# A change to a kernel

A Trainium2 kernel in raw Bass. Each change is traced through the code before it is run; then its result is given, and at the end why.

## The inputs

The reference program's inputs, by name, type and shape:

~~~text
L0_attn_x: float32 [8, 512, 128]
L0_attn_mask: int32 [4, 256]
L0_attn_Wq: float32 [128, 128]
L0_attn_bq: float32 [128]
L0_attn_Wk: float32 [128, 128]
L0_attn_bk: float32 [128]
L0_attn_Wv: float32 [128, 128]
L0_attn_bv: float32 [128]
L0_attn_Wo: float32 [128, 128]
L0_attn_bo: float32 [128]
L0_ffn_sim_matrix: float32 [128, 16]
L0_ffn_gates: float32 [16]
L0_ffn_q_proj: float32 [16, 128, 64]
L0_ffn_k_proj: float32 [16, 128, 64]
L0_ffn_v_proj: float32 [16, 128, 64]
L0_ffn_o_proj: float32 [16, 64, 128]
~~~

## The kernel

This version passes the check below. Parts that the changes do not touch are left out, as marked.

~~~python
from contextlib import ExitStack
import concourse.bass as bass
from concourse import mybir
F32 = mybir.dt.float32
F16 = mybir.dt.float16
BF16 = mybir.dt.bfloat16
ALU = mybir.AluOpType
ACT = mybir.ActivationFunctionType
AX = mybir.AxisListType
P = 128
BIG = 1.0e30
LN_EPS = 1e-5
NORM_EPS = 1e-12
DEN_EPS = 1e-6
def due(count):
    return not isinstance(count, int) or count > 0
class Chain:
    def __init__(self, engine, semaphore, per_pass, index):
        self.engine, self.semaphore, self.n = engine, semaphore, 0
        self.per_pass, self.index = per_pass, index
    def step(self, instruction):
        self.n += 1
        instruction.then_inc(self.semaphore, 1)
        self.engine.wait_ge(self.semaphore, self.index * self.per_pass + self.n)
    def end(self):
        assert self.n == self.per_pass, self.n
def build(nc, x_in, wq_in, bq_in, wk_in, bk_in, wv_in, bv_in, wo_in, bo_in,
          sim_in, gates_in, eq_in, ek_in, ev_in, eo_in, out):
    B, T, D = x_in.shape
    E, _, HD = eq_in.shape
    NT = T // P
    C = 32
    CT = P // C
    NC = T // C
    H, M = 16, 8
    G = 4
    S4 = H // G
    M1 = M + 1
# ... lines 39 to 44 stand in the diff
    ND = NC // DB
    SCALE = float(HD) ** -0.5
    assert D == P and H * M == D and NC == 16 and ND * DB == NC - 1
    ctx = ExitStack()
    with ctx:
        def sb(name, shape, dt=F32):
            return ctx.enter_context(nc.sbuf_tensor(name, shape, dt))
        def sem(name):
            return ctx.enter_context(nc.semaphore(name))
        ident = sb("ident", [P, P])
        ident_bf = sb("ident_bf", [P, P], BF16)
        ones = sb("ones", [P, P])
        future_bf = sb("future_bf", [P, P], BF16)
        past = sb("past", [P, C])
        place_mask = sb("place_mask", [P, S4])
        block_mask = sb("block_mask", [P, VW])
        pair_sel = sb("pair_sel", [P, PAIRS, 2, HD], BF16)
        rank = sb("rank", [P, E])
        half = sb("half", [P, NT])
        neg_half = sb("neg_half", [P, NT])
        half16 = sb("half16", [P, E])
        stage = sb("stage", [P, E, W3])
        w3_hi = sb("w3_hi", [P, E, W3], F16)
        w3_lo = sb("w3_lo", [P, E, W3], F16)
        lin_w = sb("lin_w", [P, 3, D])
        lin_hi = sb("lin_hi", [P, 3, D], F16)
        lin_lo = sb("lin_lo", [P, 3, D], F16)
        wv_raw = sb("wv_raw", [P, D])
        bv_raw = sb("bv_raw", [P, D])
        bv_row = sb("bv_row", [P, D])
# ... lines 75 to 77 left out
        eo = sb("eo", [P, PAIRS, D])
        sim = sb("sim", [P, E])
        sim_sq = sb("sim_sq", [P, E])
        sim_r = sb("sim_r", [P, 4, E])
        sim_hi = sb("sim_hi", [P, E], F16)
        sim_lo = sb("sim_lo", [P, E], F16)
        gates = sb("gates", [P, E])
        sig = sb("sig", [P, 3, E])
        sigmoid = sb("sigmoid", [P, E])
# ... lines 87 to 96 left out
        logit = sb("logit", [P, 2, NT, E])
        gmax = sb("gmax", [P, 8, NT])
        gate_sb = sb("gate_sb", [P, 11, NT, E])
        gexp = sb("gexp", [P, NT, E])
        rw = sb("rw", [P, NT, E])
        rw_prev = sb("rw_prev", [P, NT, E])
# ... lines 103 to 111 left out
        q_groups = sb("q_groups", [P, NC, G, C])
        k_places = sb("k_places", [P, NC, S4, C])
        k_chunks = sb("k_chunks", [P, CT, NT, D])
        v_ones = sb("v_ones", [P, NT, S4, G, M1])
        v_blocks = sb("v_blocks", [P, NC, S4, G, M1])
        scores = sb("scores", [P, NT, CT * G * C])
# ... lines 118 to 122 left out
        q_halves = sb("q_halves", [P, T], F16)
        k_high = sb("k_high", [P, T], F16)
        k_low = sb("k_low", [P, T], F16)
        smax = sb("smax", [P, NT])
        neg_max = sb("neg_max", [P, NT])
        ssum = sb("ssum", [P, NT])
        srec = sb("srec", [P, NT])
        probs = sb("probs", [P, NT, T])
        probs_t = sb("probs_t", [P, NT, T])
        attn_t = sb("attn_t", [P, T])
        rwo = sb("rwo", [P, 2, NT, E])
        rwo_parts = sb("rwo_parts", [P, NT, P], BF16)
        rwo_t = sb("rwo_t", [P, T], BF16)
        mixed = sb("mixed", [P, 2, T])
        x_res = sb("x_res", [P, NT, D])
        res = sb("res", [P, NT, D])
        out_sb = sb("out_sb", [P, NT, D])
        y_ps = [ctx.enter_context(nc.psum_tensor(f"y_ps{n}", [P, 2, 256], F32)) for n in range(2)]
        out_ps = ctx.enter_context(nc.psum_tensor("out_ps", [P, NT, D], F32))
        g_ps = [ctx.enter_context(nc.psum_tensor(f"g_ps{n}", [P, 512], F32)) for n in range(5)]
        next_hi, next_lo = xt_next[:, 0, :], xt_next[:, 1, :]
        xt_hi, xt_lo = xt_now[:, 0, :], xt_now[:, 1, :]
        y_view = [t[:, :, :].rearrange("p a b -> p (a b)")[:, 0:2 * W3] for t in y_ps]
        gate_loaded = sem("gate_loaded")
        experts_loaded = sem("experts_loaded")
        lin_loaded = sem("lin_loaded")
        out_w_loaded = sem("out_w_loaded")
        filled = sem("filled")
# ... lines 151 to 156 stand in the diff
        sim_ready = sem("sim_ready")
        lin_ready = sem("lin_ready")
        w3_ready = sem("w3_ready")
        sim_norm_read = sem("sim_norm_read")
        sim_root = sem("sim_root")
        gates_exp = sem("gates_exp")
        x_loaded = sem("x_loaded")
        stats_step = sem("stats_step")
        row_stats_ready = sem("row_stats_ready")
        var_ready = sem("var_ready")
        rstd_ready = sem("rstd_ready")
        norm_sq_ready = sem("norm_sq_ready")
        norm_ready = sem("norm_ready")
        xn_ready = sem("xn_ready")
        xt_ready = sem("xt_ready")
        xt_hi_ready = sem("xt_hi_ready")
        xt_lo_ready = sem("xt_lo_ready")
        xt_moved = sem("xt_moved")
        logits_ready = sem("logits_ready")
        logits_read = sem("logits_read")
        gate_step = sem("gate_step")
        gate_arg_ready = sem("gate_arg_ready")
        gate_exp_ready = sem("gate_exp_ready")
        rw_ready = sem("rw_ready")
        rw_kept = sem("rw_kept")
        y_ready = [sem("y_ready_v"), sem("y_ready_s")]
        y_added_v = sem("y_added_v")
        y_scaled_s = sem("y_scaled_s")
# ... lines 185 to 234 left out
                with engine.Fori(2, B - 1) as b:
                    body(b, True, True)
                body(B - 1, True, False)
            return run
        def x_of(b):
            return x_in[b].rearrange("(i p) d -> p i d", p=P)
        def out_of(b):
            return out[b].rearrange("(i p) d -> p i d", p=P)
        block = ctx.enter_context(nc.Block())
        @block.sync
        def _(sp):
            sp.dma_start(x[:, :, :], x_of(0)).then_inc(x_loaded, 16)
            sp.dma_start(sim[:, :], sim_in).then_inc(gate_loaded, 16)
            sp.dma_start(gates[:, :], gates_in.partition_broadcast(P)).then_inc(gate_loaded, 16)
            for n, w in enumerate((eq_in, ek_in, ev_in)):
                sp.dma_start(stage[:, :, n * HD:(n + 1) * HD],
                             w.rearrange("e c d -> c e d")).then_inc(experts_loaded, 16)
            sp.dma_start(eo[:, :, :], eo_in.rearrange("(p u) d c -> (u d) p c", u=2))\
              .then_inc(out_w_loaded, 16)
            sp.dma_start(wo[:, :], wo_in).then_inc(out_w_loaded, 16)
            sp.dma_start(bo_row[:, :], bo_in.partition_broadcast(P)).then_inc(out_w_loaded, 16)
            def body(b, attn, norm):
                if norm:
                    sp.wait_ge(xn_ready, (b + 1) * NT)
                    sp.dma_start(x[:, :, :], x_of(b + 1)).then_inc(x_loaded, 16)
                if attn:
                    if due(b - 1):
                        sp.wait_ge(res_ready, b - 1)
                    sp.dma_start(x_res[:, :, :], x_of(b - 1)).then_inc(xr_loaded, 16)
                if due(b * NT):
                    sp.wait_ge(la_ready, b * NT)
                sp.wait_ge(v_ready, b + 1)
                for s in range(S4):
                    for j in range(CT):
                        sp.dma_start(v_blocks[C * s:C * s + C, j:NC:CT, s, :, :],
                                     v_ones[C * j:C * j + C, :, s, :, :]).then_inc(v_spread, 16)
                if attn:
                    if due(b):
                        sp.wait_ge(out_ready, b)
                    sp.dma_start(out_of(b - 1), out_sb[:, :, :]).then_inc(out_stored, 16)
            passes(body)(sp)
            sp.wait_ge(res_ready, B - 1)
            sp.dma_start(x_res[:, :, :], x_of(B - 1)).then_inc(xr_loaded, 16)
            sp.wait_ge(out_ready, B)
            sp.dma_start(out_of(B - 1), out_sb[:, :, :]).then_inc(out_stored, 16)
            sp.wait_ge(out_stored, 16 * B)
        @block.gpsimd
        def _(pool):
            g = nc.gpsimd
            g.memset(ident[:, :], 0.0).then_inc(filled, 1)
            g.memset(ones[:, :], 1.0)
            g.memset(half[:, :], 0.5)
            g.memset(half16[:, :], 0.5)
            g.memset(neg_half[:, :], -0.5).then_inc(filled, 1)
            pool.wait_ge(filled, 2)
            g.affine_select(out=ident[:, :], in_=ident[:, :], compare_op=ALU.not_equal,
                            fill=1.0, base=0, pattern=[[-1, P]], channel_multiplier=1)\
             .then_inc(ident_ready, 1)
            def norm_powers(n):
                pool.wait_ge(var_ready, n + 1)
                if due(n * NT):
                    pool.wait_ge(xn_ready, n * NT)
# ... lines 297 to 308 left out
            def y_add(b, first, last):
                for n in range(first, last):
                    i, p = n // PAIRS, n % PAIRS
# ... lines 312 to 314 left out
                    pool.wait_ge(y_scaled_s, (b * NT * (PAIRS // 2) + i * (PAIRS // 2) + p // 2 + 1) * 2)
# ... lines 316 to 319 left out
            def y_finish(b, i):
                pool.wait_ge(y_added_s, b * NT * ADDS + (i + 1) * ADDS)
                pool.wait_ge(y_added_v, (b * NT + i + 1) * PAIRS)
# ... lines 323 to 326 left out
                pool.wait_ge(y_summed, b * NT + i + 1)
                if due(b):
                    pool.wait_ge(attn_ready, b)
                if due(b):
                    pool.wait_ge(qk_tr_ready, b)
                odd, even = (y_sum[:, i, u, :].rearrange("p (n d) -> p n d", d=HD).unsqueeze(2)
                             .broadcast_to([P, 3, 2, HD]) for u in range(2))
                g.tensor_tensor(qkv[:, i, :, :, :], odd, even, ALU.add).then_inc(qkv_ready, 1)
            def place_k(b):
                pool.wait_ge(k_ready, b + 1)
                if due(b * NT):
                    pool.wait_ge(score_ready, b * NT)
                for s in range(2, S4):
                    g.tensor_tensor(k_places[:, :, s, :], k_t[:, :].rearrange("p (c t) -> p c t", t=C),
                                    place_mask[:, s:s + 1].unsqueeze(2).broadcast_to([P, NC, C]), ALU.mult)\
                     .then_inc(k_places_ready, 1)
            def state_add(b, first, last):
                for c in range(first, last):
                    pool.wait_ge(d_masked, b * ND + c // DB + 1)
                    if c == 0:
                        if due(b * NT):
                            pool.wait_ge(la_ready, b * NT)
                    else:
                        if due(b * (NC - 1) + c):
                            pool.wait_ge(state_ready, b * (NC - 1) + c)
                    g.tensor_tensor(state[:, c + 1, :], state[:, c, :], d_state[:, c, :], ALU.add)\
                     .then_inc(state_ready, 1)
            norm_powers(0)
# ... lines 355 to 371 stand in the diff
            for s in range(S4):
                rows = slice(C * s, C * s + C)
                consts.step(g.affine_select(out=past[rows, :], in_=past[rows, :], compare_op=ALU.is_ge,
# ... lines 375 to 388 stand in the diff
                                            pattern=[[-2, PAIRS], [-1, 2], [0, HD]],
                                            channel_multiplier=1))
            consts.end()
            g.memset(y_sum[:, 0, 0, 0:1], 0.0).then_inc(const_ready, 1)
            def body(b, attn, norm):
                place_k(b)
                y_add(b, 0, 8)
                if attn:
                    residual(b - 1)
                y_add(b, 8, 12)
                state_add(b, 0, 3)
                y_add(b, 12, 16)
                state_add(b, 3, 6)
                if norm:
                    norm_powers(b + 1)
                state_add(b, 6, 9)
                y_add(b, 16, 20)
                state_add(b, 9, 12)
                y_add(b, 20, 22)
                state_add(b, 12, 15)
                y_add(b, 22, 24)
                y_finish(b, 0)
                y_add(b, 24, 28)
                y_finish(b, 1)
                y_add(b, 28, 30)
                y_finish(b, 2)
                y_add(b, 30, 32)
                y_finish(b, 3)
# ... lines 417 to 419 left out
        def _(act):
            a_ = nc.scalar
# ... lines 422 to 426 left out
            act.dma_start(bv_raw[:, :], bv_in.partition_broadcast(P)).then_inc(lin_loaded, 16)
            act.wait_ge(gate_loaded, 16 * 2)
            a_.activation(sig[:, 0, :], gates[:, :], ACT.Exp, scale=-1.0).then_inc(gates_exp, 1)
            def xt_high(n):
# ... lines 431 to 435 left out
                a_.activation(next_hi, g_ps[4][:, :], ACT.Copy).then_inc(xt_hi_ready, 1)
            def gate_exp(n):
                act.wait_ge(gate_arg_ready, n + 1)
                a_.activation(gexp[:, :, :], gate_sb[:, 10, :, :], ACT.Exp).then_inc(gate_exp_ready, 1)
            def y_scale(b, first, last):
                for n in range(first, last):
                    i, p = n // PAIRS, n % PAIRS
# ... lines 443 to 453 left out
                    for u in range(2):
                        dst = acc_s[:, i, u, :] if p == 1 else y_tmp[:, count % TMP, u, :]
                        a_.activation(dst, y_view[1][:, u * W3:(u + 1) * W3], ACT.Copy,
                                      scale=rw[:, i, 2 * p + u:2 * p + u + 1]).then_inc(y_scaled_s, 1)
            def elu_pieces(b):
                for n in range(2):
# ... lines 460 to 462 left out
                    a_.activation(elu_e[:, n, :], g_ps[2 + n][:, :], ACT.Exp, bias=bqk[:, n:n + 1])\
                      .then_inc(elu_parts, 1)
                    a_.activation(elu_r[:, n, :], g_ps[2 + n][:, :], ACT.Relu, bias=bqk[:, n:n + 1])\
                      .then_inc(elu_parts, 1)
            def group_q(b, first, last):
# ... lines 468 to 470 left out
                for g in range(first, last):
                    rows = slice(C * g, C * g + C)
                    a_.activation(q_groups[rows, :, g, :],
                                  q_t[rows, :].rearrange("p (c t) -> p c t", t=C), ACT.Copy)\
                      .then_inc(q_groups_ready, 1)
            def chunk_k(b, first, last):
# ... lines 477 to 479 left out
                for j in range(first, last):
                    rows = slice(C * j, C * j + C)
                    a_.activation(k_chunks[rows, j, :, :],
                                  g_ps[2][rows, :].rearrange("p (i f) -> p i f", f=D), ACT.Copy)\
                      .then_inc(k_chunks_ready, 1)
            def soft_exp(a, i):
# ... lines 486 to 491 left out
                a_.activation(probs[:, i, 0:n], g_ps[i % 2][:, 0:n], ACT.Exp, bias=neg_max[:, i:i + 1],
                              scale=SCALE, accum_out=ssum[:, i:i + 1]).then_inc(probs_ready, 1)
            def probs_out(a, i):
                act.wait_ge(probs_tr_ready, a * NT + i + 1)
                if due(a):
                    act.wait_ge(attn_ready, a)
                a_.activation(probs_t[:, 0:i + 1, i * P:(i + 1) * P],
                              g_ps[i % 2][:, 0:(i + 1) * P].rearrange("p (k q) -> p k q", q=P), ACT.Copy)\
                  .then_inc(probs_t_ready, 1)
            def qk_high(a):
                act.wait_ge(qk_tr_ready, a + 1)
                if due(a):
                    act.wait_ge(s_ready, a * NT)
                a_.activation(q_halves[:, :], g_ps[0][:, :], ACT.Copy).then_inc(qk_high_ready, 1)
                a_.activation(k_high[:, :], g_ps[1][:, :], ACT.Copy).then_inc(qk_high_ready, 1)
            def attn_out(a):
                act.wait_ge(attn_ready, a + 1)
                if due(a):
                    act.wait_ge(mixed_ready, a * PAIRS)
                a_.activation(attn_t[:, :], g_ps[0][:, :], ACT.Copy).then_inc(attn_t_ready, 1)
                act.wait_ge(rwo_tr_ready, a + 1)
                if due(a):
                    act.wait_ge(rwb_ready, a * PAIRS)
                a_.activation(rwo_t[:, :], g_ps[1].bitcast(BF16)[:, 0:T], ACT.Copy)\
                  .then_inc(rwo_t_ready, 1)
            def val_out(b):
                act.wait_ge(val_tr_ready, b + 1)
                if due(b):
                    act.wait_ge(wo_added, b)
# ... lines 521 to 530 stand in the diff
                if attn:
                    qk_high(b - 1)
                y_scale(b, 2, 4)
                group_q(b, 0, 2)
                y_scale(b, 4, 6)
                group_q(b, 2, 4)
                if attn:
                    soft_exp(b - 1, 0)
                chunk_k(b, 0, 2)
                if attn:
                    soft_exp(b - 1, 1)
                y_scale(b, 6, 8)
                chunk_k(b, 2, 4)
                if attn:
                    soft_exp(b - 1, 2)
                y_scale(b, 8, 10)
                if attn:
                    soft_exp(b - 1, 3)
                y_scale(b, 10, 12)
                if attn:
                    probs_out(b - 1, 0)
                y_scale(b, 12, 14)
                if attn:
                    probs_out(b - 1, 1)
                y_scale(b, 14, 16)
                if attn:
                    probs_out(b - 1, 2)
                    probs_out(b - 1, 3)
# ... lines 559 to 579 left out
        def _(dve):
# ... lines 581 to 585 left out
            def variance(n):
                st = Chain(dve, stats_step, STATS, n)
# ... lines 588 to 594 left out
            def normalise(n, st):
# ... lines 596 to 598 left out
                v.tensor_scalar(nrm[:, 1, :], nrm[:, 4, :], float(D), None, ALU.mult)\
# ... lines 600 to 602 left out
                for i in range(NT):
                    v.tensor_scalar(xn[:, i, :], x[:, i, :], mv[:, i, 0:1], rstd[:, i:i + 1],
                                    ALU.subtract, ALU.mult).then_inc(xn_ready, 1)
# ... lines 606 to 610 left out
            def xt_low(n):
                dve.wait_ge(xt_hi_ready, n + 1)
                v.tensor_tensor(next_lo, g_ps[4][:, :], next_hi, ALU.subtract).then_inc(xt_lo_ready, 1)
            def xt_move(n):
                dve.wait_ge(xt_lo_ready, n + 1)
                if due(n * YN // 2):
                    dve.wait_ge(y_ready[0], n * YN // 2)
                if due(n * YN // 2):
                    dve.wait_ge(y_ready[1], n * YN // 2)
                v.tensor_copy(xt_now[:, :, :], xt_next[:, :, :]).then_inc(xt_moved, 1)
            GATES = 19
            def over_e(t):
                return t.unsqueeze(2).broadcast_to([P, NT, E])
            def over_i(t):
                return t.unsqueeze(1).broadcast_to([P, NT, E])
# ... lines 626 to 630 left out
            def gate_logits(n):
                st = Chain(dve, gate_step, GATES, n)
                dve.wait_ge(logits_ready, n + 1)
                v.tensor_tensor(logit[:, 0, :, :], g_ps[2][:, 0:NT * E].rearrange("p (i e) -> p i e", e=E),
                                over_e(nrm[:, 3, :]), ALU.mult).then_inc(logits_read, 1)
                dve.wait_ge(logits_read, n + 1)
                st.step(v.tensor_tensor(logits, logit[:, 0, :, :], over_i(sigmoid[:, :]), ALU.subtract))
                st.step(v.tensor_reduce(top, logits, AX.X, ALU.max))
                st.step(v.tensor_scalar(top_relu, top, 0.0, None, ALU.max))
                v.scalar_tensor_tensor(out=gate_sb[:, 10, :, :], in0=logits, scalar=0.0, in1=over_e(top_relu),
                                       op0=ALU.max, op1=ALU.subtract).then_inc(gate_arg_ready, 1)
                return st
            def gate_first(st):
                st.step(v.tensor_tensor(below, logits, over_e(top), ALU.subtract))
                st.step(v.scalar_tensor_tensor(out=ranked, in0=below, scalar=0.0, in1=over_i(rank[:, :]),
                                               op0=ALU.is_ge, op1=ALU.mult))
                st.step(v.tensor_reduce(top_rank, ranked, AX.X, ALU.max))
                st.step(v.tensor_tensor(first, ranked, over_e(top_rank), ALU.is_ge))
            def gate_second(st):
# ... lines 650 to 652 left out
                st.step(v.tensor_tensor(below2, rest, over_e(second), ALU.subtract))
                st.step(v.scalar_tensor_tensor(out=ranked2, in0=below2, scalar=0.0, in1=over_i(rank[:, :]),
                                               op0=ALU.is_ge, op1=ALU.mult))
            def gate_active(n, st):
                st.step(v.tensor_reduce(second_rank, ranked2, AX.X, ALU.max))
                st.step(v.tensor_tensor(both, ranked2, over_e(second_rank), ALU.is_ge))
# ... lines 659 to 676 left out
            def y_add(b, first, last):
                for n in range(first, last):
                    i, p = n // PAIRS, n % PAIRS
# ... lines 680 to 698 left out
            def values(b):
# ... lines 700 to 704 left out
                v.tensor_tensor(v_ones[:, :, :, :, 0:M].rearrange("p i s g m -> p (i s g) m"),
                                g_ps[4][:, :].rearrange("p (a m) -> p a m", m=M),
                                bv_row[:, :].unsqueeze(1).broadcast_to([P, NT, D]), ALU.add)\
                 .then_inc(v_ready, 1)
            def elu(b, first, last):
                for n in range(first, last):
                    dst, ready = ((q_t, q_ready), (k_t, k_ready))[n]
                    dve.wait_ge(elu_parts, b * 4 + 2 * n + 2)
                    if n == 0:
                        if due(b * NT):
                            dve.wait_ge(la_ready, b * NT)
                        if due(b * G):
                            dve.wait_ge(q_groups_ready, b * G)
                    else:
                        if due(b):
                            dve.wait_ge(k_tok_ready, b)
                        if due(b * S4):
                            dve.wait_ge(k_places_ready, b * S4)
                    v.scalar_tensor_tensor(out=dst[:, :], in0=elu_e[:, n, :], scalar=1.0, in1=elu_r[:, n, :],
                                           op0=ALU.min, op1=ALU.add).then_inc(ready, 1)
            def place_k(b):
# ... lines 726 to 728 left out
                for s in range(2):
                    v.tensor_scalar(k_places[:, :, s, :], k_t[:, :].rearrange("p (c t) -> p c t", t=C),
                                    place_mask[:, s:s + 1], None, ALU.mult).then_inc(k_places_ready, 1)
            def mask_scores(b, i):
# ... lines 733 to 735 left out
                v.tensor_tensor(scores[:, i, :].rearrange("p (a q) -> p a q", q=C),
                                g_ps[3 + i % 2][:, :].rearrange("p (a q) -> p a q", q=C),
                                past[:, :].unsqueeze(1).broadcast_to([P, CT * G, C]), ALU.mult)\
# ... lines 739 to 747 left out
            def la_values(b, n):
                st = Chain(dve, den_step, 2, b * 2 + n)
# ... lines 750 to 753 left out
                st.step(v.tensor_scalar(den[:, n, 0, :].unsqueeze(2), o[:, :, M:M1], DEN_EPS, None, ALU.add))
                st.step(v.reciprocal(den[:, n, 1, :], den[:, n, 0, :]))
                v.tensor_tensor(val[:, 2 * n:2 * n + 2, :].rearrange("p i (a m) -> p (i a) m", m=M),
                                o[:, :, 0:M], den[:, n, 1, :].unsqueeze(2).broadcast_to([P, 2 * H, M]),
                                ALU.mult).then_inc(val_ready, 1)
            def qk_low(a):
                dve.wait_ge(qk_high_ready, 2 * a + 1)
                v.tensor_tensor(q_halves[HD:P, :], g_ps[0][HD:P, :], q_halves[HD:P, :], ALU.subtract)\
                 .then_inc(qk_low_ready, 1)
                dve.wait_ge(qk_high_ready, 2 * a + 2)
                v.tensor_tensor(k_low[:, :], g_ps[1][:, :], k_high[:, :], ALU.subtract)\
# ... lines 765 to 773 left out
                    dve.wait_ge(probs_ready, a * NT)
                v.tensor_scalar(neg_max[:, i:i + 1], smax[:, i:i + 1], -SCALE, None, ALU.mult)\
                 .then_inc(neg_max_ready, 1)
            def output_weights(a):
                st = Chain(dve, rwo_step, 5, a)
                dve.wait_ge(probs_ready, (a + 1) * NT)
                dve.wait_ge(rw_kept, a + 1)
                if due(a):
                    dve.wait_ge(rwo_tr_ready, a)
                st.step(v.reciprocal(srec[:, :], ssum[:, :]))
                st.step(v.tensor_tensor(rwo[:, 0, :, :], rw_prev[:, :, :], over_e(srec[:, :]), ALU.mult))
                st.step(v.tensor_copy(rwo_parts[:, :, 0:E], rwo[:, 0, :, :]))
                st.step(v.tensor_tensor(rwo[:, 1, :, :], rwo[:, 0, :, :], rwo_parts[:, :, 0:E], ALU.subtract))
                st.step(v.tensor_copy(rwo_parts[:, :, E:2 * E], rwo[:, 1, :, :]))
                v.tensor_tensor(rwo_parts[:, :, 2 * E:3 * E], rwo[:, 1, :, :], rwo_parts[:, :, E:2 * E],
                                ALU.subtract).then_inc(rwo_ready, 1)
                st.end()
            def mix(a, p):
                dve.wait_ge(rwb_ready, a * PAIRS + p + 1)
                dve.wait_ge(attn_t_ready, a + 1)
                if due(a * PAIRS + max(p - 1, 0)):
                    dve.wait_ge(pair_added, a * PAIRS + max(p - 1, 0))
                v.tensor_tensor(mixed[:, p % 2, :], g_ps[p % 2][:, :], attn_t[:, :], ALU.mult)\
                 .then_inc(mixed_ready, 1)
            def finish(a):
                dve.wait_ge(pair_added, (a + 1) * PAIRS)
                dve.wait_ge(res_ready, a + 1)
                if due(a * 16):
# ... lines 802 to 811 stand in the diff
            v.tensor_copy(sim_r[:, 0, :], g_ps[0][:, 0:E]).then_inc(sim_norm_read, 1)
# ... lines 813 to 818 stand in the diff
            consts.step(v.tensor_tensor(sim_r[:, 0, :], sim[:, :], sim_r[:, 3, :], ALU.mult))
# ... lines 820 to 851 stand in the diff
                y_add(b, 2, 4)
                if attn:
                    qk_low(b - 1)
                values(b)
                y_add(b, 4, 6)
                place_k(b)
                if attn:
                    row_max(b - 1, 0)
                    row_max(b - 1, 1)
# ... lines 861 to 866 stand in the diff
                if norm:
                    row_stats(b + 1, 0, 2)
                if attn:
                    row_max(b - 1, 3)
                y_add(b, 10, 12)
                mask_states(b, 0)
                mask_scores(b, 2)
                if norm:
                    row_stats(b + 1, 2, NT)
                y_add(b, 12, 14)
                mask_scores(b, 3)
                mask_states(b, 1)
                if norm:
                    st = variance(b + 1)
                y_add(b, 14, 16)
                mask_states(b, 2)
                if attn:
                    output_weights(b - 1)
                y_add(b, 16, 18)
                mask_states(b, 3)
                if norm:
                    normalise(b + 1, st)
                y_add(b, 18, 20)
                mask_states(b, 4)
                if norm:
                    xt_low(b + 1)
                if attn:
                    mix(b - 1, 0)
# ... lines 895 to 898 left out
                if norm:
                    gate = gate_logits(b + 1)
                la_values(b, 0)
                y_add(b, 22, 24)
                if norm:
                    gate_first(gate)
# ... lines 905 to 907 left out
                if norm:
                    gate_second(gate)
# ... lines 910 to 919 left out
                if norm:
                    xt_move(b + 1)
                y_add(b, 30, 32)
                keep_weights(b)
                if norm:
                    gate_active(b + 1, gate)
# ... lines 926 to 934 left out
            for p in range(PAIRS):
# ... lines 936 to 938 left out
        def _(pe):
# ... lines 940 to 945 left out
                if done is not None:
                    last.then_inc(done, 1)
            pe.wait_ge(ident_ready, 1)
            pe.wait_ge(dve_const_step, 1)
            t_.matmul(g_ps[0][:, 0:E], ones[:, :], sim_sq[:, :], start=True, stop=True).then_inc(sim_norm, 1)
            def tile(t, i):
                return t[:, i * P:(i + 1) * P]
            def xn_transpose(n):
                pe.wait_ge(xn_ready, (n + 1) * NT)
                if due(n * NT):
                    pe.wait_ge(score_masked, n * NT)
                for i in range(NT):
                    last = t_.transpose(tile(g_ps[4], i), xn[:, i, :], ident[:, :])
                last.then_inc(xt_ready, 1)
            def gate_logits(n):
                pe.wait_ge(xt_lo_ready, n + 1)
                if due(n * ND):
                    pe.wait_ge(d_masked, n * ND)
                for i in range(NT):
                    product(g_ps[2][:, i * E:(i + 1) * E], (tile(next_hi, i), tile(next_lo, i)),
                            (sim_hi[:, :], sim_lo[:, :]), logits_ready if i == NT - 1 else None)
            def y_pairs(b, first, last):
                for n in range(first, last):
                    i, p = n // PAIRS, n % PAIRS
                    if n % 2 == 0:
                        if due(b * YN + n):
                            pe.wait_ge(y_added_v, b * YN + n)
                    else:
# ... lines 974 to 979 stand in the diff
            def projections(b):
                pe.wait_ge(xt_moved, b + 1)
                if due(b):
                    pe.wait_ge(val_t_ready, b)
                for n in range(2):
                    if n == 1:
                        if due(b * 2):
                            pe.wait_ge(val_ready, b * 2)
                    product(g_ps[2 + n][:, :], (lin_hi[:, n, :], lin_lo[:, n, :]),
                            (xt_hi[:, :], xt_lo[:, :]), proj_ready)
                for i in range(NT):
                    product(tile(g_ps[4], i), (tile(xt_hi, i), tile(xt_lo, i)),
                            (lin_hi[:, 2, :], lin_lo[:, 2, :]), proj_ready if i == NT - 1 else None)
            def k_to_tokens(b):
                pe.wait_ge(k_ready, b + 1)
                pe.wait_ge(elu_parts, b * 4 + 2)
                for i in range(NT):
                    last = t_.transpose(tile(g_ps[2], i), tile(k_t, i), ident[:, :])
                last.then_inc(k_tok_ready, 1)
            def score(b, i):
                pe.wait_ge(k_places_ready, (b + 1) * S4)
                pe.wait_ge(q_groups_ready, (b + 1) * G)
                if i == 0:
                    pe.wait_ge(elu_parts, b * 4 + 4)
                elif i == 1:
                    pe.wait_ge(v_ready, b + 1)
                else:
                    if due(b * NT + i - 1):
                        pe.wait_ge(score_masked, b * NT + i - 1)
                for j in range(CT):
                    c = i * CT + j
                    last = t_.matmul(tile(g_ps[3 + i % 2], j),
                                     k_places[:, c, :, :].rearrange("p s t -> p (s t)"),
                                     q_groups[:, c, :, :].rearrange("p g t -> p (g t)"), start=True, stop=True)
                last.then_inc(score_ready, 1)
            def chunk_states(b, n):
# ... lines 1016 to 1023 left out
                for m in range(DB):
                    c = n * DB + m
                    i, j = c // CT, c % CT
                    last = t_.matmul(g_ps[2 + n % 2][:, m * VW:(m + 1) * VW], k_chunks[:, j, i, :],
# ... lines 1028 to 1030 left out
            def la_tile(b, i, norm):
# ... lines 1032 to 1041 left out
                for j in range(CT):
                    c = i * CT + j
                    t_.matmul(o[C * j:C * j + C, :], q_t[:, c * C:(c + 1) * C],
                              state[:, c, :].rearrange("p (s g m) -> p g s m", s=S4, g=G),
                              start=True, stop=False, skip_group_check=True)
                for g in range(G):
                    for j in range(CT):
                        c = i * CT + j
                        last = t_.matmul(o[C * j:C * j + C, g * S4 * M1:(g + 1) * S4 * M1],
                                         scores[:, i, (j * G + g) * C:(j * G + g + 1) * C],
                                         v_blocks[:, c, :, g, :], start=False, stop=(g == G - 1),
# ... lines 1053 to 1070 left out
            def qk_transpose(a):
                pe.wait_ge(qkv_ready, (a + 1) * NT)
                if due(a * PAIRS):
                    pe.wait_ge(mixed_ready, a * PAIRS)
# ... lines 1075 to 1101 left out
            def attend(a):
# ... lines 1103 to 1108 left out
                pe.wait_ge(rwo_ready, a + 1)
                for i in range(NT):
                    last = t_.transpose(g_ps[1].bitcast(BF16)[:, i * P:(i + 1) * P], rwo_parts[:, i, :],
                                        ident_bf[:, :])
                last.then_inc(rwo_tr_ready, 1)
            def spread_weights(a, p):
                pe.wait_ge(rwo_t_ready, a + 1)
                if p < 2:
                    pe.wait_ge(attn_t_ready, a + 1)
                else:
                    if due(a * PAIRS + p - 1):
                        pe.wait_ge(mixed_ready, a * PAIRS + p - 1)
                t_.matmul(g_ps[p % 2][:, :], pair_sel[:, p, :, :].rearrange("p u d -> p (u d)"), rwo_t[:, :],
                          start=True, stop=True).then_inc(rwb_ready, 1)
            def add_pair(a, p):
                pe.wait_ge(mixed_ready, a * PAIRS + p + 1)
                for i in range(NT):
                    last = t_.matmul(out_ps[:, i, :], mixed[:, p % 2, i * P:(i + 1) * P], eo[:, p, :],
                                     start=False, stop=(p == PAIRS - 1 and i == NT - 1),
                                     skip_group_check=True)
                last.then_inc(pair_added, 1)
            def output_pair(a, p):
                add_pair(a, p)
                if p + 2 < PAIRS:
                    spread_weights(a, p + 2)
            xn_transpose(0)
            pe.wait_ge(sim_ready, 1)
            gate_logits(0)
# ... lines 1137 to 1144 stand in the diff
                    qk_transpose(b - 1)
                y_pairs(b, 2, 4)
                k_to_tokens(b)
                y_pairs(b, 4, 6)
                if attn:
                    soft_scores(b - 1, 0)
                    soft_scores(b - 1, 1)
                    start_output(b - 1)
                y_pairs(b, 6, 8)
                if attn:
                    soft_scores(b - 1, 2)
                score(b, 0)
                score(b, 1)
                y_pairs(b, 8, 10)
                if attn:
                    soft_scores(b - 1, 3)
                chunk_states(b, 0)
                y_pairs(b, 10, 12)
                score(b, 2)
                if attn:
                    probs_transpose(b - 1, 0)
                y_pairs(b, 12, 14)
                score(b, 3)
                chunk_states(b, 1)
                if attn:
                    probs_transpose(b - 1, 1)
                y_pairs(b, 14, 16)
                chunk_states(b, 2)
# ... lines 1173 to 1190 left out
                if norm:
                    gate_logits(b + 1)
# ... lines 1193 to 1227 left out
            for p in range(PAIRS):
# ... lines 1229 to 1232 left out
def kernel(**inputs):
# ... lines 1234 to 1239 left out
    for name in _INS:
        a = _np.ascontiguousarray(inputs[name])
        arrays[name] = a
        args.append(nc.dram_tensor(name, a.shape, _mybir.dt.from_np(a.dtype), kind="ExternalInput").ap())
    shape = inputs["L0_attn_x"].shape
    args.append(nc.dram_tensor("out", shape, _mybir.dt.float32, kind="ExternalOutput").ap())
# ... lines 1246 to 1248 left out
~~~

## The check

Each version is built for the chip and then run in the instruction-level simulator with its race detector on. The run must end, and the outputs must be finite and agree with the reference within bounds. A version can fail by a data race, a semaphore race, a deadlock, NaN or inf, wrong values, a read of memory that it has not written, or a refusal by the build. The simulator fills memory that was never written with NaN and refuses most reads of bytes that still belong to an earlier tile.

## Change 1, to the kernel above

~~~diff
--- before.py
+++ after.py
@@ -39,6 +39,7 @@
     VW = H * M1
     W3 = 3 * HD
     PAIRS = E // 2
+    W3_PARTS = 4
     YN = NT * PAIRS
     TMP = 4
     DB = 3
@@ -151,6 +152,9 @@
         ident_ready = sem("ident_ready")
         const_step = sem("const_step")
         const_ready = sem("const_ready")
+        rank_ready = sem("rank_ready")
+        places_ready = sem("places_ready")
+        zeros_ready = sem("zeros_ready")
         dve_const_step = sem("dve_const_step")
         w3_hi_ready = sem("w3_hi_ready")
         sim_norm = sem("sim_norm")
@@ -355,17 +359,23 @@
             pool.wait_ge(sim_norm_read, 1)
             g.tensor_tensor(sim_r[:, 1, :], sim_r[:, 0, :], half16[:, :], ALU.pow).then_inc(sim_root, 1)
             for e in range(E):
-                g.memset(rank[:, e:e + 1], float(E - e))
+                last = g.memset(rank[:, e:e + 1], float(E - e))
+            last.then_inc(rank_ready, 1)
             for t in (past, place_mask, block_mask):
                 g.memset(t[:, :], 1.0)
             g.memset(v_ones[:, :, :, :, :], 1.0)
-            g.memset(pair_sel[:, :, :, :], 0.0)
-            g.memset(q_groups[:, :, :, :], 0.0)
             g.memset(state[:, 0, :], 0.0)
             g.memset(future_bf[:, :], 0.0).then_inc(filled, 1)
             pool.wait_ge(filled, 3)
             pool.wait_ge(ident_ready, 1)
             consts = Chain(pool, const_step, 19, 0)
+            for side, base in ((1, 0), (-1, M - 1)):
+                for s in range(S4):
+                    rows = slice(C * s, C * s + C)
+                    consts.step(g.affine_select(out=place_mask[rows, :], in_=place_mask[rows, :],
+                                                compare_op=ALU.is_ge, fill=0.0, base=base,
+                                                pattern=[[-side * M, S4]], channel_multiplier=side))
+            g.memset(pair_sel[:, :, :, :], 0.0).then_inc(places_ready, 1)
             consts.step(g.tensor_copy(ident_bf[:, :], ident[:, :]))
             consts.step(g.affine_select(out=future_bf[:, :], in_=future_bf[:, :], compare_op=ALU.is_ge,
                                         fill=-BIG, base=0, pattern=[[-1, P]], channel_multiplier=1))
@@ -375,14 +385,10 @@
                                             fill=0.0, base=0, pattern=[[1, C]], channel_multiplier=-1))
             view = block_mask[:, :].rearrange("p (s g m) -> p s g m", s=S4, g=G)
             for side, base in ((1, 0), (-1, M - 1)):
-                for s in range(S4):
-                    rows = slice(C * s, C * s + C)
-                    consts.step(g.affine_select(out=place_mask[rows, :], in_=place_mask[rows, :],
-                                                compare_op=ALU.is_ge, fill=0.0, base=base,
-                                                pattern=[[-side * M, S4]], channel_multiplier=side))
                 consts.step(g.affine_select(out=view, in_=view, compare_op=ALU.is_ge, fill=0.0, base=base,
                                             pattern=[[-side * M, S4], [-side * M * S4, G], [0, M1]],
                                             channel_multiplier=side))
+            pool.wait_ge(places_ready, 1)
             for part in range(3):
                 consts.step(g.affine_select(out=pair_sel[:, :, :, :], in_=pair_sel[:, :, :, :],
                                             compare_op=ALU.not_equal, fill=1.0, base=-E * part,
@@ -521,10 +527,12 @@
                 a_.activation(val_t[:, :], g_ps[2][:, :], ACT.Copy).then_inc(val_t_ready, 1)
             xt_high(0)
             act.wait_ge(experts_loaded, 16 * 3)
-            a_.activation(w3_hi[:, :, :], stage[:, :, :], ACT.Copy).then_inc(w3_hi_ready, 1)
+            for n in range(W3_PARTS):
+                part = slice(n * E // W3_PARTS, (n + 1) * E // W3_PARTS)
+                a_.activation(w3_hi[:, part, :], stage[:, part, :], ACT.Copy).then_inc(w3_hi_ready, 1)
             gate_exp(0)
             act.wait_ge(lin_loaded, 16 * 6)
-            act.wait_ge(const_ready, 1)
+            act.wait_ge(zeros_ready, 1)
             def body(b, attn, norm):
                 elu_pieces(b)
                 y_scale(b, 0, 2)
@@ -802,10 +810,12 @@
                     dve.wait_ge(out_stored, a * 16)
                 v.tensor_tensor(out_sb[:, :, :], out_ps[:, :, :], res[:, :, :], ALU.add)\
                  .then_inc(out_ready, 1)
+            for t in (k_chunks, rwo_parts):
+                v.memset(t[tuple(slice(None) for _ in t.shape)], 0.0)
             row_stats(0, 0, NT)
             st = variance(0)
             dve.wait_ge(gate_loaded, 16 * 2)
-            consts = Chain(dve, dve_const_step, 11, 0)
+            consts = Chain(dve, dve_const_step, 10, 0)
             consts.step(v.tensor_tensor(sim_sq[:, :], sim[:, :], sim[:, :], ALU.mult))
             normalise(0, st)
             dve.wait_ge(sim_norm, 1)
@@ -813,6 +823,7 @@
             dve.wait_ge(gates_exp, 1)
             consts.step(v.tensor_scalar(sig[:, 1, :], sig[:, 0, :], 1.0, None, ALU.add))
             consts.step(v.reciprocal(sigmoid[:, :], sig[:, 1, :]))
+            v.memset(q_groups[:, :, :, :], 0.0).then_inc(zeros_ready, 1)
             dve.wait_ge(sim_root, 1)
             consts.step(v.tensor_scalar(sim_r[:, 2, :], sim_r[:, 1, :], NORM_EPS, None, ALU.max))
             consts.step(v.reciprocal(sim_r[:, 3, :], sim_r[:, 2, :]))
@@ -820,32 +831,37 @@
             consts.step(v.tensor_copy(sim_hi[:, :], sim_r[:, 0, :]))
             v.tensor_tensor(sim_lo[:, :], sim_r[:, 0, :], sim_hi[:, :], ALU.subtract).then_inc(sim_ready, 1)
             xt_low(0)
+            xt_move(0)
+            gate = gate_logits(0)
             dve.wait_ge(lin_loaded, 16 * 6)
             by_place = "p (g s m) -> p s g m"
+            v.tensor_copy(bv_row[:, :].rearrange("p (s g m) -> p s g m", g=G, m=M),
+                          bv_raw[:, :].rearrange(by_place, g=G, m=M))
             consts.step(v.tensor_copy(lin_w[:, 2, :].rearrange("p (s g m) -> p s g m", g=G, m=M),
                                       wv_raw[:, :].rearrange(by_place, g=G, m=M)))
-            consts.step(v.tensor_copy(bv_row[:, :].rearrange("p (s g m) -> p s g m", g=G, m=M),
-                                      bv_raw[:, :].rearrange(by_place, g=G, m=M)))
             consts.step(v.tensor_copy(lin_hi[:, :, :], lin_w[:, :, :]))
             v.tensor_tensor(lin_lo[:, :, :], lin_w[:, :, :], lin_hi[:, :, :], ALU.subtract)\
              .then_inc(lin_ready, 1)
-            for t in (k_chunks, v_blocks, rwo_parts):
-                v.memset(t[tuple(slice(None) for _ in t.shape)], 0.0)
-            dve.wait_ge(const_ready, 1)
-            gate = gate_logits(0)
+            dve.wait_ge(rank_ready, 1)
             gate_first(gate)
+            def w3_low(n):
+                part = slice(n * E // W3_PARTS, (n + 1) * E // W3_PARTS)
+                dve.wait_ge(w3_hi_ready, n + 1)
+                v.tensor_tensor(w3_lo[:, part, :], stage[:, part, :], w3_hi[:, part, :], ALU.subtract)\
+                 .then_inc(w3_ready, 1)
+            w3_low(0)
             gate_second(gate)
-            xt_move(0)
-            dve.wait_ge(w3_hi_ready, 1)
-            v.tensor_tensor(w3_lo[:, :, :], stage[:, :, :], w3_hi[:, :, :], ALU.subtract)\
-             .then_inc(w3_ready, 1)
             gate_active(0, gate)
             gate_weights(0)
+            dve.wait_ge(places_ready, 1)
             consts.step(v.memset(wait_pad[:, :], 0.0))
             consts.end()
             def body(b, attn, norm):
                 elu(b, 0, 1)
                 y_add(b, 0, 2)
+                if isinstance(b, int) and b == 0:
+                    for n in range(1, W3_PARTS):
+                        w3_low(n)
                 elu(b, 1, 2)
                 if attn and (not isinstance(b, int) or b > 1):
                     finish(b - 2)
@@ -861,6 +877,8 @@
                 y_add(b, 6, 8)
                 if attn:
                     row_max(b - 1, 2)
+                if isinstance(b, int) and b == 0:
+                    dve.wait_ge(const_ready, 1)
                 mask_scores(b, 0)
                 y_add(b, 8, 10)
                 mask_scores(b, 1)
@@ -974,6 +992,8 @@
                         if due(b * YN + n - 1):
                             pe.wait_ge(y_scaled_s, b * YN + n - 1)
                     cols = slice(2 * p, 2 * p + 2)
+                    if isinstance(b, int) and b == 0 and i == 0:
+                        pe.wait_ge(w3_ready, p * W3_PARTS // PAIRS + 1)
                     product(y_view[n % 2], (tile(xt_hi, i), tile(xt_lo, i)),
                             (w3_hi[:, cols, :].rearrange("p a b -> p (a b)"),
                              w3_lo[:, cols, :].rearrange("p a b -> p (a b)")), y_ready[n % 2])
@@ -1137,8 +1157,7 @@
             pe.wait_ge(lin_ready, 1)
             def body(b, attn, norm):
                 projections(b)
-                if isinstance(b, int) and b == 0:
-                    pe.wait_ge(w3_ready, 1)
+                if isinstance(b, int) and b == 1:
                     pe.wait_ge(const_ready, 1)
                 y_pairs(b, 0, 2)
                 if attn:
~~~

### Trace

1. The diff, hunk by hunk.
- `W3_PARTS = 4` is new.
- Three semaphores are new: `rank_ready`, `places_ready`, `zeros_ready`.
- Pool setup: the `rank` memsets now signal. The `pair_sel` memset moves behind eight `place_mask` selects and increments `places_ready`. The `q_groups` memset leaves Pool.
- Pool: the `place_mask` selects leave the later loop, and `pool.wait_ge(places_ready, 1)` comes before the `pair_sel` selects.
- Scalar: `w3_hi` is copied in four parts, and the last setup wait is on `zeros_ready` instead of `const_ready`.
- Vector start: `k_chunks` and `rwo_parts` are zeroed first, and the chain drops from 11 to 10. `q_groups` is zeroed with `zeros_ready`.
- Vector setup: `xt_move(0)` and `gate_logits(0)` move up. `bv_row` leaves the chain. The old zero loop over `k_chunks, v_blocks, rwo_parts` goes. `w3_low` is new, and `const_ready` is now waited for before `mask_scores(0, 0)`.
- Tensor: a `w3_ready` wait per pair in the first tile of pass 0. The `const_ready` wait moves to pass 1.

2. Do the chain counts still agree? Pool: `ident_bf` 1, `future_bf` 1, `past` 4, `place_mask` 2 × 4 = 8, `block_mask` 2, `pair_sel` 3, which is 19 as declared. Vector: `sim_sq`, `sig`, `sigmoid`, the max, its reciprocal, the product, `sim_hi`, `lin_w`, `lin_hi`, `wait_pad`, which is 10. Both asserts hold.

3. Split weights. The call `y_pairs(b, 30, 32)`'s counterpart `y_add(b, 30, 32)` with NT = 4 gives PAIRS = 8 and E = 16. Part n covers experts 4n to 4n+3. Pair p reads experts 2p and 2p+1 and waits for `p * 4 // 8 + 1`: p = 0, 1 need 1; p = 2, 3 need 2; p = 6, 7 need 4 (experts 12 to 15). Each wait covers its columns. `w3_low(n)` waits for `w3_hi_ready` n + 1, and Scalar makes all four parts before its body.

4. Can that split stall? Vector runs `w3_low(0)` in setup, then `y_add(0, 0, 2)`, then parts 1 to 3. The Tensor engine needs only part 0 for pairs 0 and 1, so `y_add` gets its products before the later parts are required. Pair 2 waits for value 2, which Vector supplies without needing pair 2. No cycle appears in the printed lines.

5. PSUM bank `g_ps[2]`: `gate_logits(0)` on Vector reads it, and `projections(0)` writes it. Its own `xt_moved` wait is now met before that read, because `xt_move(0)` runs first. Is the read left exposed? The Tensor engine has `pe.wait_ge(lin_ready, 1)` before the body, and the increment of `lin_ready` comes after `dve.wait_ge(logits_read, n + 1)` on Vector. The read is finished by then.

6. Waits that went with `const_ready`. Scalar writes `q_groups` in `group_q` and `k_chunks` in `chunk_k`. The `q_groups` zeroing carries `zeros_ready`, and `k_chunks` is zeroed earlier on the same in-order Vector queue, with completed chain steps between. Vector reads `place_mask` in `place_k` after `places_ready`, whose increment follows the eight stepped selects. `values(0)` overwrites part of `v_ones`, which Pool filled with 1.0 before `filled` reached 3; `places_ready` comes after that wait, so this is ordered too. `rank` is covered by `rank_ready` on the last of Pool's memsets.

7. `past` is read by `mask_scores(0, 0)` after the new wait, and the printed call of `mask_states(0, 0)` is later still. The Tensor engine uses `ident_bf`, `pair_sel` and `future_bf` only for attention, which begins in pass 1 behind its `const_ready` wait. `state[:, 0, :]` is set before `filled` 3, and the tile products come after masked scores, so after `const_ready`.

8. Zeroed buffers. Who now writes `v_blocks`? The old loop `for t in (k_chunks, v_blocks, rwo_parts)` zeroed it. The new one is `for t in (k_chunks, rwo_parts)`, and `q_groups` has its own line. Pool's printed memsets name `v_ones`, `pair_sel`, `state` and others, not `v_blocks`. The only printed writer left is the sync engine's DMA: `v_blocks[C * s:C * s + C, j:NC:CT, s, :, :]`.

9. Is that coverage enough? The buffer is [128, 16, 4, 4, 9]. For s = 0 the DMAs fill partitions 0–31 at place 0 only. For s = 1 they fill 32–63 at place 1, and for s = 3, 96–127 at place 3. Over j = 0..3 all 16 chunks are reached. So each partition holds one of its four places, 16 × 36 × 4 = 2304 bytes of 9216. Three quarters stay unwritten.

10. Are those bytes read? In `la_tile`, the moving operand is `v_blocks[:, c, :, g, :]`: all 128 partitions and all four places. For c = 0, g = 0, output column place 1 sums over partitions 0–31 as well, where place 1 was never written. The product with `scores` is NaN whatever the score, zero included. The same holds for middle chunk 7 and chunk 15.

11. Does anything downstream remove it? The sums land in `o[...]`, from which `la_values` computes `den` by `reciprocal` and then `val`; NaN survives both. `val` goes on to `val_t` and the output. Every tile of every pass is affected. Left-out lines are unchanged text; a second zeroing hidden there would have made the removed one redundant, and none is printed.

12. Weighing: the reordered waits in steps 3 to 7 close. The lost zero fill of `v_blocks` is certain on every schedule and is met in the first `la_tile` of pass 0. The cause is unwritten memory, but a raw SBUF tensor has no earlier tile to trip a refusal; the fill value is NaN, so the failure should show as NaN in `o`, `val` and the output rather than as a separate read refusal. Forecast: the version fails with NaN.

Verdict before the run: it produces NaN or inf (chance of passing: 4 in 100).

### Result

The version read memory that it had not written, or went out of bounds.

~~~text
RuntimeError: Attempt to read data for sbuf tensor v_blocks (id: 68) accessed memory that's partially uninitialized
~~~

## Trying a fix

Steps 8 to 10 found it. The partially uninitialized tensor `v_blocks` (id: 68) is the one left out of `for t in (k_chunks, rwo_parts):`. Returning it there zeroes it before `values(0)` raises `v_ready`, hence before the spreading DMAs. The simulator refuses the read instead of passing NaN on.

~~~diff
--- before.py
+++ after.py
@@ -811,5 +811,5 @@
                 v.tensor_tensor(out_sb[:, :, :], out_ps[:, :, :], res[:, :, :], ALU.add)\
                  .then_inc(out_ready, 1)
-            for t in (k_chunks, rwo_parts):
+            for t in (k_chunks, v_blocks, rwo_parts):
                 v.memset(t[tuple(slice(None) for _ in t.shape)], 0.0)
             row_stats(0, 0, NT)
~~~

The memset fills all of `v_blocks` first, and completed Vector chain steps lie between it and the `v_ready` increment that the sync engine awaits, so the DMAs cannot be overwritten by zeros. No semaphore or chain count moves and no buffer is added. The remaining risk is a second fault hidden by this read, such as a race from the moved `const_ready` waits; the printed orders close, so a pass is likely. Chance of passing: 90 in 100.

The patched version passed the check.

The run confirms that the fill cures the fault in the simulator; the patched version was not run on a chip. `v_ready` already orders the fill before the DMAs, so no wait is added. The patch gives up taking this memset off Vector, where it now precedes `row_stats(0, 0, NT)`. A fill on Pool would also do, with a semaphore that sync awaits before its first DMAs into `v_blocks`.

## Why change 1 failed

The rule that decides the case comes from the message: the simulator refuses a plain matmul's read of SBUF bytes that nothing has written. Before the change, Vector's memset of the whole buffer stood ahead of `values(0)` on the same queue, and the zeros outside the spread blocks lasted through all passes. By the code a chip would be harmed too: the matmul sums whatever those bytes hold, weighted by `scores`, into the output (not run).

The trace in hindsight. The trace had the cause right and the kind of failure wrong. Steps 8 to 10 decided it, and their byte counts hold.

Step 12 is false where it argues that "a raw SBUF tensor has no earlier tile to trip a refusal" and expects NaN "rather than as a separate read refusal". A refusal for unwritten bytes needs no earlier tile, and it came before any NaN could reach `o`, `val` or the output.

Step 11 rested partly on left-out lines when it ruled out a hidden second zeroing; the result settles that doubt. The failing run did not settle the moved waits of steps 3 to 7. The patched version keeps them and passes in the simulator.

To carry over. When a change splits or moves a group of zero fills, look for a new fill of every buffer of the old loop; where there is none, compare the bytes its remaining writers cover with the bytes that later instructions read. In this simulator a partly unwritten operand of a plain matmul, such as `v_blocks` here, is refused at the read, before NaN can spread.
